# Scalar-engine synchronisation around the copies of tile windows from PSUM into the ring

A Trainium2 kernel in raw Bass, reviewed for correctness before it was run.

## The reference

~~~python
import numpy as np
import jax
import jax.numpy as jnp
def _softmax(x, axis=-1):
    return jax.nn.softmax(x, axis=axis)
def _gelu(x):
    return jax.nn.gelu(x, approximate=True)
def _silu(x):
    return jax.nn.silu(x)
def _sigmoid(x):
    return jax.nn.sigmoid(x)
def _layernorm(x, axis=-1, eps=1e-05):
    m = jnp.mean(x, axis=axis, keepdims=True)
    v = jnp.var(x, axis=axis, keepdims=True)
    return (x - m) / jnp.sqrt(v + eps)
def _scatter_add(tgt, idx, src, axis=0):
    return tgt.at[idx].add(src)
def _segment_sum(src, seg, n):
    return jax.ops.segment_sum(src, seg, n)
kernel_name = 'mk_gnn_resnorm_d1_gnn_r8_1375a5'
def setup_inputs(seed: int=0):
    np.random.seed(seed)
    _w = jnp.asarray
    def _rec_inputs():
        import jax
        import jax.numpy as jnp
        _gk = jax.random.key(seed)
        x = -0.000202 + 1 * jax.random.normal(jax.random.fold_in(_gk, 1), (6250, 128), jnp.float32)
        _s = jax.random.randint(jax.random.fold_in(_gk, 2), (50000,), 0, 6250, jnp.int32)
        _d = jax.random.randint(jax.random.fold_in(_gk, 3), (50000,), 0, 6250, jnp.int32)
        _loop = jnp.arange(6250, dtype=jnp.int32)
        src = jnp.concatenate([_s, _d, _loop])
        dst = jnp.concatenate([_d, _s, _loop])
        _o = jnp.argsort(dst, stable=True)
        src = src[_o]
        dst = dst[_o]
        edge_type_40 = jax.random.randint(jax.random.fold_in(_gk, 13), (106250,), 0, 40, jnp.int32)
        return (x, src, dst, edge_type_40)
    x, src, dst, edge_type_40 = _rec_inputs()
    def _L0_gnn_setup():
        import jax, jax.numpy as jnp
        import numpy as np
        N, E, D, R = (6250, 200000, 128, 40)
        DIFFUSION_STEPS = 1
        key = jax.random.key(seed)
        ks = jax.random.split(key, 8)
        return {'h': jax.random.normal(ks[0], (N, D), dtype=jnp.float32), 'rFeatures': jax.random.normal(ks[1], (R, D), dtype=jnp.float32), 'relation_weights': jax.random.normal(ks[2], (R, D, D), dtype=jnp.float32) * (1.0 / np.sqrt(D)), 'loop_weight': jax.random.normal(ks[3], (D, D), dtype=jnp.float32) * (1.0 / np.sqrt(D)), 'norm': jax.random.uniform(ks[4], (N, 1), dtype=jnp.float32), 'edge_src': jax.random.randint(ks[5], (E,), 0, N, dtype=jnp.int32), 'edge_dst': jax.random.randint(ks[6], (E,), 0, N, dtype=jnp.int32), 'edge_type': jax.random.randint(ks[7], (E,), 0, R, dtype=jnp.int32)}
    _L0_gnn_all = _L0_gnn_setup()
    _L0_gnn_in = {k: v for k, v in _L0_gnn_all.items() if k in ('rFeatures', 'relation_weights', 'loop_weight')}
    del _L0_gnn_all
    return {'x': x, 'src': src, 'dst': dst, 'edge_type_40': edge_type_40, 'L0_gnn_rFeatures': _L0_gnn_in['rFeatures'], 'L0_gnn_relation_weights': _L0_gnn_in['relation_weights'], 'L0_gnn_loop_weight': _L0_gnn_in['loop_weight']}
def reference(x, src, dst, edge_type_40, L0_gnn_rFeatures, L0_gnn_relation_weights, L0_gnn_loop_weight):
    import jax
    import jax.numpy as jnp
    def _L0_gnn_ref(h, rFeatures, relation_weights, loop_weight, norm, edge_src, edge_dst, edge_type):
        import jax, jax.numpy as jnp
        import numpy as np
        N, E, D, R = (6250, 200000, 128, 40)
        DIFFUSION_STEPS = 1
        n, d = h.shape
        r = relation_weights.shape[0]
        seg = edge_dst.astype(jnp.int32) * r + edge_type.astype(jnp.int32)
        for _ in range(DIFFUSION_STEPS):
            S = jax.ops.segment_sum(h[edge_src], seg, num_segments=n * r).reshape(n, r, d)
            cnt = jax.ops.segment_sum(jnp.ones(edge_src.shape, h.dtype), seg, num_segments=n * r).reshape(n, r)
            agg = jnp.einsum('nrd,rdf->nf', S, relation_weights) + cnt @ rFeatures
            h = agg * norm
        h = jax.nn.relu(h + h @ loop_weight)
        return h
    deg = jnp.maximum(jax.ops.segment_sum(jnp.ones(dst.shape, jnp.float32), dst, num_segments=6250), 1.0)
    deg_isqrt = deg ** (-0.5)
    x = _layernorm(x + _L0_gnn_ref(x, L0_gnn_rFeatures, L0_gnn_relation_weights, L0_gnn_loop_weight, deg_isqrt[:, None], src, dst, edge_type_40), axis=-1)
    return x
_drawn_inputs = setup_inputs
def setup_inputs(seed=0):
    import zlib
    import numpy as np
    out = dict(_drawn_inputs(seed))
    spreads = {}
    factors = {}
    for name, (base, spread) in spreads.items():
        noise = np.random.default_rng([zlib.crc32(name.encode()), seed]).standard_normal(out[name].shape)
        drawn = base * np.exp(spread * noise) if base else spread * noise
        out[name] = jnp.asarray(drawn.astype(out[name].dtype))
    for name, factor in factors.items():
        out[name] = (out[name] * factor).astype(out[name].dtype)
    return out
~~~

## The kernel before

This version passed the check below.

Parts that the change does not touch are left out, as marked.

~~~python
from contextlib import ExitStack
import concourse.bass as bass
from concourse import mybir
ALU = mybir.AluOpType
AX = mybir.AxisListType
F32 = mybir.dt.float32
BF16 = mybir.dt.bfloat16
FP16 = mybir.dt.float16
I32 = mybir.dt.int32
U8 = mybir.dt.uint8
F32R = mybir.dt.float32r
P = 128
N, E, D, R = 6250, 106250, 128, 40
EPS = 1e-05
BANK = 512
BLOCK = P
BLOCKS = -(-N // BLOCK)
LAST_ROWS = N - (BLOCKS - 1) * BLOCK
TPB = 17
TILES = BLOCKS * TPB
FULL = E // P
REST = E - FULL * P
assert TILES * P >= E
WIN = 12
COLS = R + 1
SEGS = 4
SEG = BLOCK + WIN
AHEAD = 7
BEHIND = 5
LEAD, LEAD_STEP = 17, 4
COLS_T = TILES + TPB
POS = 20
ROUND_SHIFT = 10
ROUND_MULT = -(-(1 << ROUND_SHIFT) // SEGS)
assert all(b * ROUND_MULT >> ROUND_SHIFT == b // SEGS for b in range(BLOCKS + 1))
HOTS = 8
HALF = 8
HALVES = [range(0, HALF), range(HALF, TPB)]
BANKS = 6
assert AHEAD >= BANKS and HOTS > AHEAD
PAIR = 2
assert HALF % PAIR == 0
SAFE = 6
SUMS_FROM = 10
SUMS_LATE = 9
LAST_LATE = 8
LAST_SUMS_FROM = 9
LAST_SHARE = 3
FIN_TILE, FIN_LAST_TILE = 3, 11
FIN_AT, DEG_AT = 8, 16
LN_STEPS = 9
W_LOAD = 5
W_LOADS = R // W_LOAD + 1
CHECKS = 7
CLEARS = range(0, 1), range(1, 2)
USED = -(-E // P)
RAW = 2 * TPB
GROUPS = -(-TPB // 2)
HIGH_AHEAD = 4
LOW_AHEAD = 3
LAST = BLOCKS - 1
FREE_W = 25
PLAIN_BLOCKS = 3
PLAIN = PLAIN_BLOCKS * TPB
X_ROWS = N // P
X_LEFT = N - P * X_ROWS
STAGE = 4
STAGES = X_ROWS // STAGE + 1
assert X_ROWS % STAGE == 0
STAGE_BUFS = 8
X_BUFS = 2
STAGED_FIRST = 2
STAGED_BEFORE = 5
HIGH_AT = {0: (4, 6, 15), 1: (0, 2)}
LOW_AT = {0: (1, 2, 4, 6, 8, 16), 1: (1, 4)}
G_NODES = 448
G_CHUNKS = BLOCKS * BLOCK // G_NODES
G_RELS = 4
G_GROUPS = R // G_RELS
G_SETUP = 2
G_STEPS = 3 + R + 3 * G_CHUNKS
assert G_CHUNKS * G_NODES == BLOCKS * BLOCK and G_GROUPS * G_RELS == R
PARTS = 2
# ... lines 84 to 96 left out
USERS = bank_users()
BANK_OF = {user: n % BANKS for n, user in enumerate(USERS)}
LAST_USER = {user: USERS[n - BANKS] for n, user in enumerate(USERS) if n >= BANKS}
def bank_of(t):
    return BANK_OF["tile", t]
def build(nc, x, src_main, src_rest, dst_main, dst_rest, type_main, type_rest, r_features, relation_w, loop_w, out):
    with ExitStack() as ctx:
        x_parts = nc.dram_tensor("x_parts", [N, PARTS * D], F32, kind="Internal").ap()
        def sb(name, shape, dt):
            return ctx.enter_context(nc.sbuf_tensor(name, shape, dt))
        def psum(name, shape, dt=F32):
            return ctx.enter_context(nc.psum_tensor(name, shape, dt))
        def sem(name):
            return ctx.enter_context(nc.semaphore(name))
# ... lines 111 to 223 left out
        hot_ready = sem("hot_ready")
        tile_done = sem("tile_done")
        copied = sem("copied")
        added = sem("added")
        merged = sem("merged")
# ... lines 229 to 237 left out
        last_counted = sem("last_counted")
        def at_least(eng, s, v):
            if not isinstance(v, int) or v > 0:
                eng.wait_ge(s, v)
# ... lines 242 to 249 left out
        def clear_ring(copy, segs):
# ... lines 251 to 253 left out
            ins.then_inc(ring_zero, 1)
        def tiles_of(i):
            return min(TPB, USED - i * TPB) if isinstance(i, int) else TPB
        def gathers_into(k, t):
            return len(range(k, t + 1, TPB))
        def rows_in_tile(t):
            return min(P, E - t * P)
        def gathers_through(t):
            return t + 1
# ... lines 263 to 288 left out
        def pair_rows(i, j):
            n = min(2 * j + 2, tiles_of(i)) - 2 * j
            at = slice(2 * j, 2 * j + n)
            if isinstance(i, int):
# ... lines 293 to 306 left out
            eng.load(which, general[0:1, 0:1])
            with eng.If_eq(which, 0):
                in_order()
            with eng.Else():
                in_general()
        def g_tiles(tile):
            def loop_on(eng):
                tile(0)
                with eng.Fori(1, TILES) as t:
                    tile(t)
            return loop_on
        def column(t):
            return slice(t, t + 1) if isinstance(t, int) else bass.ds(t, 1)
        def nodes(c):
            return slice(c * BLOCK, (c + 1) * BLOCK) if isinstance(c, int) else bass.ds(c * BLOCK, BLOCK)
        def g_finish(eng, step):
            step(3, False, False, False, True)
            with eng.Fori(4, BLOCKS + 1) as i:
                step(i, False, False, False, True)
            for i in range(BLOCKS + 1, BLOCKS + 3):
                step(i, False, False, False, True)
        block = ctx.enter_context(nc.Block())
        @block.sync
        def _(sp):
            sp.dma_start(src[:, 0:TPB], src_main[:, 0:TPB]).then_inc(first_src_loaded, 16)
            for t, main in ((dst, dst_main), (typ, type_main)):
                sp.dma_start(t[:, 0:FULL], main).then_inc(edges_loaded, 16)
            sp.wait_ge(padded, 1)
            for t, rest in ((dst, dst_rest), (typ, type_rest)):
                sp.dma_start(t[0:REST, FULL:FULL + 1], rest).then_inc(edges_loaded, 16)
            def stage_load(n):
                _, rows_each, of, _ = stage_rows(n)
                b, use = stage_buf(n)
                to = stage_space(n)[0]
                if b >= X_BUFS:
                    to, of = to.rearrange("p m h d -> p m (h d)"), of.rearrange("p (m h) d -> p m (h d)", h=2)
                elif rows_each == 1:
                    to = to.rearrange("p n d -> p (n d)")
                if use:
                    sp.wait_ge(stage_low, n - X_BUFS + 1 if use > 1 else n - STAGE_BUFS + 1)
                sp.dma_start(to, of).then_inc(stage_loaded[b], 16)
            def stage_store(n):
                _, rows_each, _, to = stage_rows(n)
                of = stage_space(n)[1].bitcast(F32)
                sp.wait_ge(stage_low, n + 1)
                sp.dma_start(to, of.rearrange("p n c d -> p n (c d)") if rows_each > 1 else of.rearrange(
                    "p n c d -> p (n c d)")).then_inc(staged[stage_buf(n)[0]], 16)
            for n in range(STAGE_BUFS // 2):
                stage_load(n)
            sp.dma_start(src[:, TPB:FULL], src_main[:, TPB:FULL]).then_inc(src_loaded, 16)
            sp.dma_start(src[0:REST, FULL:FULL + 1], src_rest).then_inc(src_loaded, 16)
            for n in range(STAGE_BUFS // 2, STAGE_BUFS):
                stage_load(n)
            sp.dma_start(loop[:], loop_w).then_inc(loop_loaded, 16)
            sp.dma_start(x_blk[:], x[0:P, :]).then_inc(x_blk_loaded, 16)
            sp.wait_ge(const_done, 1)
            sp.dma_start(w[0:R, R, :], r_features).then_inc(w_loaded, 16)
            for n in range(STAGED_FIRST):
                stage_store(n)
                stage_load(n + STAGE_BUFS)
            w_v = relation_w.rearrange("r d f -> d r f")
            for r in range(FREE_W, R, W_LOAD):
                sp.dma_start(w[:, r:r + W_LOAD, :], w_v[:, r:r + W_LOAD]).then_inc(w_loaded, 16)
            sp.wait_ge(pos_done, 1)
            sp.dma_start(pos[:].rearrange("o (b k) -> o b k", k=POS)[:, :, 0:TPB], pos_2d[:, 0:TPB]).then_inc(pos_ready, 16)
            sp.wait_ge(pos_ready, 16)
            def w_load(r):
                sp.dma_start(w[:, r:r + W_LOAD, :], w_v[:, r:r + W_LOAD]).then_inc(w_loaded, 16)
            def in_order():
                for n in range(STAGED_FIRST, STAGES):
                    stage_store(n)
                    if STAGE_BUFS <= n and n + X_BUFS < STAGES:
                        stage_load(n + X_BUFS)
                    if 0 <= n - 3 < FREE_W // W_LOAD:
                        w_load((n - 3) * W_LOAD)
            def g_load(t):
                if not isinstance(t, int):
                    sp.wait_ge(g_step, t * G_STEPS + G_SETUP)
                sp.dma_start(g_src[:], src[:, column(t)]).then_inc(g_idx, 16)
            def in_general():
                for r in range(0, FREE_W, W_LOAD):
                    w_load(r)
                sp.wait_ge(src_loaded, 2 * 16)
                g_tiles(g_load)(sp)
            path(sp, in_order, in_general)
        @block.gpsimd
        def _(pool):
            nc.gpsimd.memset(src[:, FULL:], 0)
            nc.gpsimd.memset(typ[:, FULL:], 0)
            nc.gpsimd.memset(dst[:, FULL:], N).then_inc(padded, 1)
            nc.gpsimd.memset(head, N)
            nc.gpsimd.memset(head_next, N).then_inc(padded, 1)
            nc.gpsimd.memset(w[:, R, :], 0.0)
            nc.gpsimd.memset(ones[:], 1.0)
            nc.gpsimd.memset(ident[:], 0.0).then_inc(const_done, 1)
            nc.gpsimd.iota(iota_i, pattern=[[1, R * WIN]], base=0, channel_multiplier=0)
            nc.gpsimd.iota(blk_i, pattern=[[0, POS]], base=0, channel_multiplier=1).then_inc(iota_done, 1)
            pool.wait_ge(const_done, 1)
            nc.gpsimd.affine_select(out=ident[:], in_=ident[:], compare_op=ALU.not_equal, fill=1.0, base=0,
                                    pattern=[[-1, P]], channel_multiplier=1).then_inc(const_done, 1)
            def gather(t):
                k = t % TPB
                at_least(pool, gathered[k], gathers_into(k, t - 1) * 16)
                n = rows_in_tile(t)
                if t >= PLAIN:
                    if t == PLAIN:
                        for b in range(STAGE_BUFS):
                            pool.wait_ge(staged[b], stage_count(b) * 16)
                    pool.wait_ge(tile_done, t - TPB + 1)
                    pool.indirect_dma_start(
                        rows[0:n, k].rearrange("p c d -> p (c d)").bitcast(F32), None, x_parts,
                        bass.IndirectOffsetOnAxis(ap=src[0:n, t:t + 1], axis=0), engine_sem=gather_issued).then_inc(
                            gathered[k], 16)
                    return
                if t >= RAW:
                    pool.wait_ge(low_done, group_of(t - RAW) + 1)
                pool.indirect_dma_start(
                    raw[:, t % RAW], None, x, bass.IndirectOffsetOnAxis(ap=src[:, t:t + 1], axis=0),
                    engine_sem=gather_issued).then_inc(gathered[k], 16)
            pool.wait_ge(first_src_loaded, 16)
            for t in range(TPB):
                gather(t)
            def in_order():
                pool.wait_ge(src_loaded, 2 * 16)
                for t in range(TPB, USED):
                    gather(t)
            def g_gather():
                pool.indirect_dma_start(g_rows, None, x, bass.IndirectOffsetOnAxis(ap=g_src[:], axis=0)).then_inc(
                    g_gathered, 16)
            def in_general():
                for k in range(TPB):
                    pool.wait_ge(gathered[k], 16)
                pool.wait_ge(g_step, G_SETUP)
                pool.wait_ge(g_idx, 16)
                g_gather()
                want, then = (pool.alloc_register(f"g_want{n}") for n in range(2))
                pool.reg_mov(then, 2 * 16)
                with pool.Fori(1, TILES):
                    pool.reg_mov(want, then)
                    pool.wait_ge(g_idx, want)
                    pool.reg_add(then, want, 16)
                    g_gather()
            path(pool, in_order, in_general)
        @block.scalar
        def _(act):
            act.wait_ge(padded, 2)
            for t, skip in ((head, 0), (head_next, 1)):
                whole_blocks, more = divmod(FULL - skip, TPB)
                act.dma_start(t[0:whole_blocks, 0:TPB], dst_main[0, skip:skip + whole_blocks * TPB].rearrange(
                    "(b k) -> b k", k=TPB)).then_inc(heads_loaded, 16)
                act.dma_start(t[whole_blocks:whole_blocks + 1, 0:more], dst_main[
                    0:1, skip + whole_blocks * TPB:FULL]).then_inc(heads_loaded, 16)
                act.dma_start(t[whole_blocks:whole_blocks + 1, more:more + 1], dst_rest[0:1, :]).then_inc(heads_loaded, 16)
            act.wait_ge(zeros_done, 1)
            clear_ring(nc.scalar.copy, CLEARS[1])
            def stage_high_part(n):
                b, use = stage_buf(n)
                act.wait_ge(stage_loaded[b], (use + 1) * 16)
                at_least(act, staged[b], use * 16)
                of, to = stage_space(n)
                to = to[:, :, 0]
                if b >= X_BUFS:
                    to = to.rearrange("p (m h) d -> p m h d", h=2)
                nc.scalar.copy(to, of).then_inc(stage_high, 1)
            def high(i, j):
                at, whole = pair_rows(i, j)
                for k in range(at.start, at.stop):
                    act.wait_ge(gathered[k], (i + 1) * 16)
                nc.scalar.copy(rows[:, at, 0], whole).then_inc(high_done, 1)
            for n in range(STAGE_BUFS):
                stage_high_part(n)
            regs = []
            def step(i, tiles, sums, late, fin):
                if tiles and isinstance(i, int):
                    act.wait_ge(pos_ready, 16)
                for k in range(TPB):
                    if tiles and k < tiles_of(i):
                        t = i * TPB + k
                        if k % 2 == 0:
                            ahead, j = pair_ahead(i, k, HIGH_AHEAD)
                            if isinstance(ahead, int) and ahead < PLAIN_BLOCKS:
                                high(ahead, j)
                        if k == 0:
                            if isinstance(i, int) and i == 0:
                                act.wait_ge(ring_zero, len(CLEARS))
                            if known(i, 2):
                                act.wait_ge(cleared, i - 1)
                        if isinstance(i, int) and k in HIGH_AT.get(i, ()):
                            stage_high_part(stage_of(STAGE_BUFS, HIGH_AT, i, k))
                        start = window(act, regs, i, k)
                        act.wait_ge(tile_done, t + 1)
                        at_least(act, copied, t)
                        nc.scalar.copy(ring[:, :, bass.ds(start + 1, WIN - 1)],
                                       win_ps[bank_of(t)][:, :, 1:WIN]).then_inc(copied, 1)
                    if fin and tiles and k == FIN_TILE:
                        copy_fin(i - 3, fin_ps(i - 3))
                    if fin and tiles and not known_less(i, LAST) and k == FIN_LAST_TILE:
                        copy_fin(LAST - 2, fin_ps(LAST - 2))
                    if late and k == 8:
                        c = i - 2
                        if known(i, 3):
                            act.wait_ge(merged, i - 2)
                        at_least(act, fin_done, c)
                        if not tiles or not known(i, 3):
                            act.wait_ge(copied, min(i * TPB, USED))
                            act.wait_ge(added, min(i * TPB, USED))
                        s = seg_start(act, c)
                        nc.scalar.copy(cnt_sb[:], ring[:, R, bass.ds(s, BLOCK)] if not isinstance(s, int) else
                                       ring[:, R, s:s + BLOCK]).then_inc(agg_ready, 1)
                    if late and k == (SUMS_LATE - 1 if known_less(i, LAST) else LAST_LATE):
                        act.wait_ge(sums_done, i - 1)
                        nc.scalar.copy(agg_sb[:], sums_of(i - 2)).then_inc(agg_ready, 1)
                    if fin:
                        c = i - 3
                        if k == 5:
                            act.wait_ge(ln, c * LN_STEPS + 1)
                            nc.scalar.sqrt(deg_root[:], deg[:]).then_inc(rooted, 1)
                        if k == 10 and known_less(i, BLOCKS + 2):
                            act.wait_ge(ln, c * LN_STEPS + 4)
                            nxt = x[(c + 1) * P:min((c + 2) * P, N), :] if isinstance(c, int) else x[
                                bass.ds((c + 1) * P, P), :]
                            act.dma_start(x_blk[0:nxt.shape[0], :], nxt).then_inc(x_blk_loaded, 16)
                        if k == 12:
                            act.wait_ge(ln, c * LN_STEPS + 7)
                            nc.scalar.sqrt(var_root[:], var_eps[:]).then_inc(rooted, 1)
                        if k == 16:
                            act.wait_ge(ln, (c + 1) * LN_STEPS)
                            to = out[c * P:min((c + 1) * P, N), :] if isinstance(c, int) else out[bass.ds(c * P, P), :]
                            act.dma_start(to, out_sb[0:to.shape[0], :]).then_inc(stored, 16)
            def copy_fin(c, ps):
                act.wait_ge(fin_done, c + 1)
                at_least(act, ln, (c - 1) * LN_STEPS + 3)
                nc.scalar.copy(fin_sb[:], ps).then_inc(fin_copied, 1)
            def g_turn(t):
                act.wait_ge(g_turned, t + 1)
                nc.scalar.copy(g_rows_t, g_turn_ps).then_inc(g_copied, 1)
            def g_finish_step(i, tiles, sums, late, fin):
                c = i - 3
                act.wait_ge(g_step, G_SETUP + TILES * G_STEPS)
                at_least(act, fin_done, c)
                nc.scalar.copy(cnt_sb[:], g_cnt[:, nodes(c)]).then_inc(agg_ready, 1)
                act.wait_ge(sums_done, c + 1)
                nc.scalar.copy(agg_sb[:], sums_of(c)).then_inc(agg_ready, 1)
                copy_fin(c, g_fin_ps)
                step(i, tiles, sums, late, fin)
            def in_general():
                g_tiles(g_turn)(act)
                g_finish(act, g_finish_step)
            def root_of_degree(c):
                act.wait_ge(ln, c * LN_STEPS + 1)
                nc.scalar.sqrt(deg_root[:], deg[:]).then_inc(rooted, 1)
            def next_x(c):
                n = min(P, N - (c + 1) * P)
                act.wait_ge(ln, c * LN_STEPS + 4)
                act.dma_start(x_blk[0:n, :], x[(c + 1) * P:(c + 1) * P + n, :]).then_inc(x_blk_loaded, 16)
            def root_and_store(c):
                n = min(P, N - c * P)
                act.wait_ge(ln, c * LN_STEPS + 7)
                nc.scalar.sqrt(var_root[:], var_eps[:]).then_inc(rooted, 1)
                act.wait_ge(ln, (c + 1) * LN_STEPS)
                act.dma_start(out[c * P:c * P + n, :], out_sb[0:n, :]).then_inc(stored, 16)
            def drain():
                s = seg_start(act, LAST - 1)
                act.wait_ge(merged, LAST - 1)
                act.wait_ge(fin_done, LAST - 1)
                nc.scalar.copy(cnt_sb[:], ring[:, R, s:s + BLOCK]).then_inc(agg_ready, 1)
                root_of_degree(LAST - 2)
                act.wait_ge(merged, LAST)
                s = seg_start(act, LAST)
                nc.scalar.copy(cnt_last[:], ring[:, R, s:s + LAST_ROWS]).then_inc(agg_ready, 1)
                next_x(LAST - 2)
                root_and_store(LAST - 2)
                act.wait_ge(sums_done, LAST)
                nc.scalar.copy(agg_sb[:], sums_of(LAST - 1)).then_inc(agg_ready, 1)
                copy_fin(LAST - 1, fin_ps(LAST - 1))
                root_of_degree(LAST - 1)
                next_x(LAST - 1)
                root_and_store(LAST - 1)
                root_of_degree(LAST)
                act.wait_ge(sums_done, LAST + 1)
                nc.scalar.copy(agg_sb[:, 0:LAST_ROWS], last_agg_ps).then_inc(agg_ready, 1)
                root_and_store(LAST)
            def in_order():
                for j in range(HIGH_AHEAD):
                    high(0, j)
                run(act, step)
                drain()
            path(act, in_order, in_general)
            act.wait_ge(stored, BLOCKS * 16)
        @block.vector
        def _(dve):
            done = [0]
            def chain(ins):
                done[0] += 1
                ins.then_inc(meta, 1)
                dve.wait_ge(meta, done[0])
            def stage_low_part(n):
                dve.wait_ge(stage_high, n + 1)
                of, parts = stage_space(n)
                high_part, low_part = (parts[:, :, part] for part in range(PARTS))
                if stage_buf(n)[0] >= X_BUFS:
                    high_part, low_part = (part.rearrange("p (m h) d -> p m h d", h=2) for part in (high_part, low_part))
                nc.vector.tensor_tensor(low_part, of, high_part.bitcast(F32), ALU.subtract).then_inc(stage_low, 1)
            nc.vector.memset(zeros[:], 0.0).then_inc(zeros_done, 1)
            nc.vector.memset(hot_type[:, :, R:], 0.0).then_inc(types_padded, 1)
            dve.wait_ge(iota_done, 1)
            nc.vector.tensor_copy(iota[:], iota_i)
            dve.wait_ge(zeros_done, 1)
            clear_ring(nc.vector.tensor_copy, CLEARS[0])
            dve.wait_ge(edges_loaded, 4 * 16)
            nc.vector.tensor_copy(typ_f[:], typ)
            chain(nc.vector.tensor_copy(dst_f[:], dst))
            for n in range(STAGED_FIRST):
                stage_low_part(n)
            dve.wait_ge(lo_spread, 1)
            half = COLS_T // 2
            for b in range(2):
                c = slice(b * half, (b + 1) * half)
                ins = nc.vector.tensor_tensor(rel_f[:, c], dst_f[:, c], lo_ps[b][:, 0:half], ALU.subtract)
            chain(ins)
            chain(nc.vector.scalar_tensor_tensor(out=key_f[:], in0=typ_f[:], scalar=float(WIN), in1=rel_f[:],
                                                 op0=ALU.mult, op1=ALU.add))
            first = half - 1
            nc.vector.tensor_tensor(after[:, 0:first], dst_f[:, 0:first], lo_ps[0][:, 1:half], ALU.subtract)
            chain(nc.vector.tensor_tensor(after[:, first:TILES], dst_f[:, first:TILES],
                                          lo_ps[1][:, 0:TILES - first], ALU.subtract))
            chain(nc.vector.memset(worst[:], 0.0))
            nc.vector.tensor_reduce(worst[:, 0:1], rel_f[:, 0:TILES], AX.X, ALU.min)
            nc.vector.tensor_reduce(worst[:, 1:2], after, AX.X, ALU.max)
            dve.wait_ge(heads_loaded, 6 * 16)
            tiles = slice(0, TPB)
            nc.vector.tensor_scalar(head_seg[:, tiles], head[:, tiles], 7, None, ALU.arith_shift_right)
            nc.vector.tensor_scalar(head_off[:, tiles], head[:, tiles], BLOCK - 1, None, ALU.bitwise_and)
            chain(nc.vector.tensor_tensor(head_gap[:, tiles], head_next[:, tiles], head[:, tiles], ALU.subtract))
            nc.vector.tensor_reduce(worst[0:BLOCKS, 2:3], head_gap[:, tiles], AX.X, ALU.max)
            nc.vector.tensor_copy(worst[0:1, 3:4], head[0:1, 0:1])
            chain(nc.vector.tensor_tensor(rounds[:, tiles], head_seg[:, tiles], blk_i[:, tiles], ALU.subtract))
            nc.vector.tensor_reduce(worst[0:BLOCKS, 4:5], rounds[:, tiles], AX.X, ALU.max)
            nc.vector.tensor_reduce(worst[0:BLOCKS, 5:6], rounds[:, tiles], AX.X, ALU.min)
            chain(nc.vector.tensor_reduce(worst[0:BLOCKS, 6:7], rounds[:, SAFE:TPB], AX.X, ALU.min))
            for n, (op, limit) in enumerate(((ALU.is_lt, 0), (ALU.is_gt, 0), (ALU.is_gt, WIN - 1), (ALU.is_gt, WIN - 1),
                                             (ALU.is_gt, 1), (ALU.is_lt, -1), (ALU.is_lt, 0))):
                ins = nc.vector.tensor_scalar(broken[:, n:n + 1], worst[:, n:n + 1], float(limit), None, op)
            ins.then_inc(broken_done, 1)
            dve.wait_ge(broken_summed, 1)
            chain(nc.vector.reduce_sum(broken_sum[:], broken_ps, AX.X))
            nc.vector.tensor_copy(general[0:1, 0:1], broken_sum[:]).then_inc(path_known, 1)
            nc.vector.scalar_tensor_tensor(out=head_off[:, tiles], in0=head_seg[:, tiles], scalar=float(SEG),
                                           in1=head_off[:, tiles], op0=ALU.mult, op1=ALU.add)
            chain(nc.vector.tensor_scalar(rounds[:, tiles], head_seg[:, tiles], float(ROUND_MULT), None, ALU.mult))
            chain(nc.vector.tensor_scalar(rounds[:, tiles], rounds[:, tiles], ROUND_SHIFT, None, ALU.arith_shift_right))
            nc.vector.scalar_tensor_tensor(out=pos_2d[:, tiles], in0=rounds[:, tiles], scalar=-float(SEGS * SEG),
                                           in1=head_off[:, tiles], op0=ALU.mult, op1=ALU.add).then_inc(pos_done, 1)
            dve.wait_ge(const_done, 2)
            dve.wait_ge(loop_loaded, 16)
            nc.vector.tensor_tensor(loop[:], loop[:], ident[:], ALU.add).then_inc(loop_done, 1)
            regs = []
            def low(i, j):
                at, whole = pair_rows(i, j)
                dve.wait_ge(high_done, i * GROUPS + j + 1)
                nc.vector.tensor_tensor(rows[:, at, 1], whole, rows[:, at, 0].bitcast(F32), ALU.subtract).then_inc(low_done, 1)
            def one_hot(t, buffer):
                nc.vector.tensor_scalar(hot[:, buffer], iota[:], key_f[:, column(t)], None, ALU.is_equal).then_inc(
                    hot_ready, 1)
            def types_span(i, h):
                ks, t = HALVES[h], i * TPB + HALVES[h][0]
                n = len(ks)
                ts = slice(t, t + n) if isinstance(t, int) else bass.ds(t, n)
                return n, ts, slice(ks[0], ks[0] + n)
            def one_hot_nodes(i, h):
                n, ts, at = types_span(i, h)
                nc.vector.tensor_tensor(
                    hot_node[:, at], iota[:, 0:WIN].unsqueeze(1).to_broadcast([P, n, WIN]),
                    rel_f[:, ts].unsqueeze(2).to_broadcast([P, n, WIN]), ALU.is_equal)
            def one_hot_types(i, h):
                n, ts, at = types_span(i, h)
                nc.vector.tensor_tensor(
                    hot_type[:, at, 0:R], iota[:, 0:R].unsqueeze(1).to_broadcast([P, n, R]),
                    typ_f[:, ts].unsqueeze(2).to_broadcast([P, n, R]), ALU.is_equal).then_inc(types_ready, 1)
            def finish(c, k, ps=fin_sb, n=P):
                if k == 4:
                    if ps is fin_sb:
# ... lines 689 to 717 left out
                if k == 14:
                    dve.wait_ge(ln, c * LN_STEPS + 8)
                    at_least(dve, stored, c * 16)
                    nc.vector.tensor_scalar(out_sb[:], y_mid[:], rstd[:], 1.0 / D, ALU.mult, ALU.mult).then_inc(ln, 1)
            def merge(i, tiles):
                dve.wait_ge(added, i * TPB + SAFE if tiles else USED)
                if not tiles:
                    dve.wait_ge(copied, USED)
                head, tail = seg_start(dve, i - 1), seg_start(dve, i - 2)
                nc.vector.tensor_tensor(
# ... lines 728 to 747 left out
            def step(i, tiles, sums, late, fin):
                c = i - 3
                for k in range(TPB):
                    if sums and known(i, 2) and k == SAFE:
                        merge(i, tiles)
                    if tiles and k < tiles_of(i):
                        t = i * TPB + k
                        if k % 2 == 0:
# ... lines 756 to 774 left out
                        start = window(dve, regs, i, k)
                        dve.wait_ge(copied, t + 1)
                        at_least(dve, added, t)
                        if k == 0 and known(i, 2):
                            dve.wait_ge(cleared, i - 1)
                        a = ring[:, :, bass.ds(start, 1)]
                        last = min(t + max(BEHIND, LEAD - t // LEAD_STEP), USED - 1)
                        dve.wait_ge(gather_issued, gathers_through(last))
                        nc.vector.tensor_tensor(a, a, win_ps[bank_of(t)][:, :, 0:1], ALU.add).then_inc(added, 1)
# ... lines 784 to 846 left out
        def _(pe):
# ... lines 848 to 857 left out
            def tile(i, k):
                t = i * TPB + k
                if k % PAIR == 0:
                    if k in (0, HALF):
                        pe.wait_ge(types_ready, 2 * i + 1 + k // HALF)
                    pair = range(t, i * TPB + min(k + PAIR, tiles_of(i)))
                    before = [LAST_USER["tile", n] for n in pair if ("tile", n) in LAST_USER]
                    pe.wait_ge(hot_ready, pair[-1] + 1)
                    at_least(pe, added, max([n + 1 for user, n in before if user == "tile"], default=0))
                    at_least(pe, fin_copied, max([c + 1 for user, c in before if user == "fin"], default=0))
                    for n in pair:
                        nc.tensor.matmul(banks[bank_of(n)][:, R * WIN:COLS * WIN], hot_type[:, n % TPB],
# ... lines 870 to 875 left out
                for part in range(PARTS):
                    ins = nc.tensor.matmul(banks[bank_of(t)][:, 0:R * WIN], of[:, part], hot[:, t % HOTS],
                                           start=False, stop=(part == PARTS - 1), skip_group_check=True)
                if k % 2 == 1 or k == tiles_of(i) - 1:
                    ins.then_inc(tile_done, 2 if k % 2 == 1 else 1)
            slots = TPB - SUMS_FROM + SUMS_LATE
            late_from = COLS * (TPB - SUMS_FROM) // slots
# ... lines 883 to 894 left out
            def finish_sums(c, ps):
                pe.wait_ge(agg_ready, 2 * (c + 1))
                if ps is g_fin_ps:
                    at_least(pe, fin_copied, c)
                else:
                    kind, n = LAST_USER["fin", c]
# ... lines 901 to 906 left out
            def step(i, tiles, sums, late, fin):
                for k in range(TPB):
                    if tiles and k < tiles_of(i):
                        tile(i, k)
                    if fin and k == FIN_TILE:
# ... lines 912 to 919 left out
                    elif tiles:
# ... lines 921 to 924 left out
                        if k == LAST_SUMS_FROM:
                            sums_from(i)
                        if LAST_SUMS_FROM <= k < tiles_of(i):
                            at = (k - LAST_SUMS_FROM) * LAST_SHARE
                            relations(range(at, at + LAST_SHARE), i - 1)
            def sums_from(i):
                if known(i, 2):
                    pe.wait_ge(merged, i - 1)
                else:
                    pe.wait_ge(added, i * TPB + SAFE)
                    pe.wait_ge(w_loaded, W_LOADS * 16)
                at_least(pe, agg_ready, 2 * (i - 2))
            def drain():
                done = (tiles_of(LAST) - LAST_SUMS_FROM) * LAST_SHARE
                relations(range(done, COLS), LAST - 1)
                seg = seg_start(pe, LAST)
# ... lines 941 to 954 left out
            def g_tile(t):
# ... lines 956 to 958 left out
                for j in range(G_GROUPS):
                    at_least(pe, g_step, t * G_STEPS + G_SETUP + 3 + j * G_RELS)
                    nc.tensor.matmul(g_prod_ps[:], g_rows_t,
                                     w[:, j * G_RELS:(j + 1) * G_RELS, :].rearrange("p r f -> p (r f)"),
# ... lines 963 to 967 left out
            def g_finish_step(i, tiles, sums, late, fin):
                c = i - 3
                pe.wait_ge(g_step, G_SETUP + TILES * G_STEPS)
                at_least(pe, agg_ready, 2 * c)
                nc.tensor.matmul(sums_of(c), w[:, R, :], g_cnt[:, nodes(c)], start=True, stop=False)
                nc.tensor.matmul(sums_of(c), ident[:], g_agg[:, nodes(c)], start=False, stop=True).then_inc(sums_done, 1)
# ... lines 974 to 985 left out
_OUT = (N, D)
def kernel(x, src, dst, edge_type_40, L0_gnn_rFeatures, L0_gnn_relation_weights, L0_gnn_loop_weight):
# ... lines 988 to 999 left out
    args = [nc.dram_tensor(k, a.shape, mybir.dt.from_np(a.dtype), kind="ExternalInput").ap() for k, a in arrays.items()]
    out = nc.dram_tensor("out", _OUT, F32, kind="ExternalOutput").ap()
# ... lines 1002 to 1005 left out
~~~

## The change

The scalar engine moves eleven of the twelve window columns of each tile from its PSUM bank into the ring, and the vector engine adds the remaining one. The tensor engine signals `tile_done` once per pair of tiles, so the scalar engine now waits once per pair instead of once per tile. The wait of each copy on the previous copy is dropped, because both sit in the same in-order queue. This should shorten the scalar engine's instruction stream and let consecutive copies follow each other closely.

~~~diff
--- before.py
+++ after.py
@@ -493,10 +493,10 @@
                                 act.wait_ge(cleared, i - 1)
                         if isinstance(i, int) and k in HIGH_AT.get(i, ()):
                             stage_high_part(stage_of(STAGE_BUFS, HIGH_AT, i, k))
                         start = window(act, regs, i, k)
-                        act.wait_ge(tile_done, t + 1)
-                        at_least(act, copied, t)
+                        if k % PAIR == 0:
+                            act.wait_ge(tile_done, i * TPB + min(k + PAIR, tiles_of(i)))
                         nc.scalar.copy(ring[:, :, bass.ds(start + 1, WIN - 1)],
                                        win_ps[bank_of(t)][:, :, 1:WIN]).then_inc(copied, 1)
                     if fin and tiles and k == FIN_TILE:
                         copy_fin(i - 3, fin_ps(i - 3))
~~~

## The check

The check is the build for the chip, then a run in the instruction-level simulator with its race detector on. The run must end, and the outputs must be finite and agree with the reference within bounds. The ways it can end:

A. it passes
B. a data race: two accesses to the same memory (SBUF, PSUM or DRAM) that nothing orders, a PSUM bank conflict among them
C. a semaphore race: a wait that different increments can meet, or an increment or clear that is not ordered with a wait and can change what the wait sees
D. deadlock or hang: instructions wait on each other for ever, whether the build finds the cycle, the simulator stops, or the run times out
E. NaN or inf turns up in an output or on the way
F. wrong values: finite, but they differ from the reference by more than the check allows
G. a read of memory that was never written or still holds another tile's data, or an access out of bounds
H. the build refuses the kernel: no space, an operand or instruction that the hardware rules do not allow, or a check of the builder such as low-precision accumulation
I. the chip stops the program with an error

## The review, before the run

**`tile_done` counts.** The tensor engine increments only when `k % 2 == 1 or k == tiles_of(i) - 1`, by 2 or by 1. After the pair that starts at even k, the total is `i * TPB + min(k + PAIR, tiles_of(i))`, which is exactly the new threshold.
- Full block: k = 16 gives min(18, 17) = 17.
- Last block: USED = 831, so 831 − 48·17 = 15 tiles. At k = 14 the threshold is 816 + 15 = 831, and the odd tile's increment of 1 reaches it.
- If `i` were a register, `tiles_of(i)` would be the constant 17, so the expression would have the same form as before.
- The old wait at an even tile could only be met at the end of the pair anyway, so no new deadlock appears. An odd tile is covered by the wait before it in the same queue.

**PSUM banks.** ACT reads `win_ps[bank_of(t)]`. DVE reads column 0 only after `dve.wait_ge(copied, t + 1)`. PE reuses a bank after `at_least(pe, added, ...)`, and `added` implies `copied`. None of this rested on the deleted wait.

**The `copied` counter.** Several copies may now be in flight, each adding 1. `high_done` already works this way: `high(0, j)` issues successive scalar copies with no mutual wait, and DVE waits on exact counts. In-order completion on one engine is therefore already accepted, and a semaphore race is unlikely.

**Ring, ACT against DVE.** Add t touches column start_t after copy t. Copy t+1 begins at start_{t+1}+1, past that column. Add t+1 touches start_{t+1}, which copy t wrote, and it waits for `copied` ≥ t+2. The `cleared` and `ring_zero` waits are unchanged.

**Ring, other readers.** The `cnt_sb` copy waits for `merged`, or for `copied` and `added` in the early step. `merged` follows `added`, which follows `copied`, so these reads stay ordered.

**Ring, ACT against ACT.** This is the place to trust least. Copy t writes `ring[:, :, bass.ds(start + 1, WIN - 1)]`, which is columns start_t+1 to start_t+11. There are 106250 edges over 6250 nodes, or 17 per node, so a 128-edge tile advances about 7.5 nodes.

Take start_0 = 0 and start_1 = 7. Copy 0 writes columns 1–11 and copy 1 writes 8–18, so columns 8–11 are written twice over all 41 groups. The order matters: copy 0 puts zeros there for nodes outside its tile, and copy 1 must replace them with sums.

The deleted `at_least(act, copied, t)` was the only semaphore that ordered these two writes. Copies read PSUM and write the ring, so this write-after-write was the wait's whole purpose. `tile_done` does not replace it, since PE's tile waits on `added` are for the bank's user six places earlier. Within a pair there is no wait at all between the two copies.

What is left is queue order. The Trainium skill's "ScalarE: Activation LUTs" page says back-to-back ACTIVATEs overlap by about 93 ns, so issue order is not completion. Its VectorE page measures same-engine dependences that go wrong without a semaphore, though those are read-after-write cases. The kernel itself waits between same-engine overlapping writes: `chain(nc.vector.memset(worst[:], 0.0))` precedes the reductions into columns of `worst`. A detector that wants a completion wait between overlapping accesses would report copy 0 against copy 1 in the first block.

The remaining doubt is whether the detector treats in-order writes of one engine as ordered. If it does, the values are right, because a simulator that runs the queue in order leaves the later copy's sums.

Shapes, dtypes, allocations and numerics are untouched. The general path does not use these copies.

Chances: A 27%, B 65%, C 3%, D 1%, E 0.5%, F 2%, G 0.5%, H 0.5%, I 0.5%.

Forecast: B.

## The result

The version failed with a data race.

~~~text
RaceCondition: Single-core race (core 0)
WRITE(ring) without proper synchronization with prior op WRITE(ring) which is Activation instruction #22, but this WRITE is only synchronized with Activation instructions through #17.
Prior Instruction I-4372 : ACT TensorCopy out=[dt.float32@ring_set:R[Activation_tmp_4377][[22960, 128], [560, 41], [1, 11]]] in=[dt.float32@win_ps0_set+1:[[512, 128], [12, 41], [1, 11]]]  update:S[copied]++1
Current Instruction I-4379 : ACT TensorCopy out=[dt.float32@ring_set:R[Activation_tmp_4384][[22960, 128], [560, 41], [1, 11]]] in=[dt.float32@win_ps1_set+1:[[512, 128], [12, 41], [1, 11]]]  update:S[copied]++1
~~~

## The repair

A later version passed the same check. Against the failing version:

~~~diff
--- before.py
+++ after.py
@@ -488,18 +488,19 @@
                                 high(ahead, j)
                         if k == 0:
                             if isinstance(i, int) and i == 0:
                                 act.wait_ge(ring_zero, len(CLEARS))
                             if known(i, 2):
                                 act.wait_ge(cleared, i - 1)
                         if isinstance(i, int) and k in HIGH_AT.get(i, ()):
                             stage_high_part(stage_of(STAGE_BUFS, HIGH_AT, i, k))
                         start = window(act, regs, i, k)
+                        act.drain()
                         if k % PAIR == 0:
                             act.wait_ge(tile_done, i * TPB + min(k + PAIR, tiles_of(i)))
                         nc.scalar.copy(ring[:, :, bass.ds(start + 1, WIN - 1)],
                                        win_ps[bank_of(t)][:, :, 1:WIN]).then_inc(copied, 1)
                     if fin and tiles and k == FIN_TILE:
                         copy_fin(i - 3, fin_ps(i - 3))
                     if fin and tiles and not known_less(i, LAST) and k == FIN_LAST_TILE:
                         copy_fin(LAST - 2, fin_ps(LAST - 2))
                     if late and k == 8:
~~~

## Why

**The fault.** The deleted line is `at_least(act, copied, t)`. It made the copy of tile t wait until the t earlier copies had signalled `copied`. The copy writes `ring[:, :, bass.ds(start + 1, WIN - 1)]`, so each tile writes eleven adjacent columns in all 41 groups.

Successive windows overlap. The graph has 106250 edges over 6250 nodes, which is 17 edges per node, so a 128-edge tile advances about 7.5 nodes on average. With starts 0 and 7, the two copies write columns 1–11 and 8–18. Columns 8–11 are written by both, and the later write must win, because it carries sums that the earlier tile did not have.

No wait that stays in the printed code makes a copy wait for the one before it:
- `tile_done` says that PE has finished a pair. The tile waits that PE makes on `added` concern earlier users of the same banks (`LAST_USER`, six places back in `USERS`), not the copy just before.
- DVE waits for `copied`, but ACT does not wait for the add that follows.
- Both copies sit in one engine queue, and the detector did not accept the scalar engine's queue order as completion.

**How the message comes about.** Both instructions in the message are this copy. The pattern `[[22960, 128], [560, 41], [1, 11]]` is the ring: 560 = SEGS · SEG = 4 · (128 + 12), 41 = COLS and 11 = WIN − 1. The sources are `win_ps0_set+1` and `win_ps1_set+1`, whose numbers fit two neighbouring places in `USERS`. The first copy is Activation instruction #22. The waits seen by the second cover that engine only "through #17", so #22 is not known to be complete and the second write to `ring` is reported.

**The repair.** The one added line is `act.drain()`, placed before the copy in every trip with a tile, odd k included. The Trainium skill's "PSUM — Partial Sum Buffer" page says that a drain waits for the engine to go fully idle. The previous copy has therefore finished before the next one starts. This restores a real order between the two writes and does not merely silence the check. It is broader than the deleted wait, since it also waits for every other scalar instruction still running.

The per-pair `tile_done` wait stays in the passing version unchanged, so that half of the edit was not the fault. Its threshold equals the total that PE posts for the pair.

Putting `at_least(act, copied, t)` back beside the per-pair wait should also order the writes (not run).

**What is not settled.** The register values of the two starts are not printed, so the overlap above rests on average figures. Which earlier wait gives "#17" cannot be read from the message. The run stopped at the race, so it does not show whether the values would have been right. It also does not show whether `copied` with several copies in flight would have met another objection; the drain takes that situation away.

## On a chip

Harm on a chip is not shown. By the timing in the Trainium skill's "ScalarE: Activation LUTs" page, a copy of 41 · 11 = 451 elements takes about 560 ns with immediate operands and overlaps the next by about 93 ns, while with starts 0 and 7 a shared column comes only about 7 elements (6 ns) earlier in the second copy's order than in the first's. On those figures the later write would land last, but that is arithmetic from a page and no chip run is shown.

## The review in hindsight

The review was right. The deciding step was asking what the deleted wait protected: copies read PSUM and write `ring`, so the only memory conflict between two copies is between their writes to `ring`. Working out columns 1–11 against 8–18, for starts 0 and 7 taken from the average, then showed that such writes overlap. The review also checked that `tile_done` could not stand in for it, and cleared the per-pair threshold, which the repaired version keeps.

One sentence is too strong: "Within a pair there is no wait at all between the two copies." The code does place waits there in some trips. `HIGH_AT` has 15 for block 0, so `stage_high_part` runs with its waits between the copies at k = 14 and k = 15. The `late` branch at k == 8 waits between the copies at k = 8 and k = 9. The visible waits in these branches do not ask for the copy just made, so the conclusion holds. The accurate statement is that no visible wait there covers the previous copy.

The review left open whether the detector takes one engine's queue as order. The run answers that for these scalar-engine copies: it does not.

## What to carry to other kernels

Before dropping a wait between two instructions of one engine, list the bytes that both touch, write against write included. If the ranges overlap, expect this detector to want a completion wait or a drain between them: for these two scalar-engine copies queue order did not count. Engines may differ: the tensor engine's successive matmuls into one bank (`for part in range(PARTS)`) have no wait between them in the passing version. When a wait for a producer is thinned to once per group, check separately the waits that stood beside it: here the `tile_done` wait could be thinned and the `copied` wait could not be dropped without a replacement.
